# A change to a kernel

A Trainium2 kernel in raw Bass. Each change is traced through the code before it is run; then its result is given, and at the end why.

## The kernel

This version passes the check below. Parts that the changes do not touch are left out, as marked.

~~~python
from contextlib import ExitStack
import numpy as np
import concourse.bass as bass
from concourse import mybir
BATCH, FEATS, DIM = 2048, 26, 128
HID1, HID2 = 512, 256
ONEHOT = [4, 6, 7, 9, 10, 15, 17, 19, 22]
VECS = FEATS + 1
PAIRS = VECS * (VECS - 1) // 2
KT, KP = 3, 126
GATHERED = [f for f in range(FEATS) if f not in ONEHOT]
TILES = 16
P = 128
LATE_SPLIT = 3
FIRST_ORDER = list(range(len(ONEHOT) - LATE_SPLIT, len(ONEHOT))) + list(range(len(ONEHOT) - LATE_SPLIT))
def pair_blocks():
    blocks, at = [], 0
    for c0, n in [(0, 2)] + [(c, 3) for c in range(2, VECS - 1, 3)]:
        width = max(c0 + n, 3)
        blocks.append((c0, n, width, at))
        at += n * width
    assert at == KT * KP
    return blocks
def order():
    return [f + 1 for f in GATHERED] + [f + 1 for f in ONEHOT] + [0]
def place(v):
    return order().index(v)
def pair_row(u, v):
    u, v = min(u, v), max(u, v)
    if u == 0:
        return P + v - 1
    return P + FEATS + (u - 1) * FEATS - u * (u - 1) // 2 + v - u - 1
def build(nc, dense_t, ids, ids_t, tables, weights, y):
    fp32, fp32r, i32 = mybir.dt.float32, mybir.dt.float32r, mybir.dt.int32
    ALU, ACT = mybir.AluOpType, mybir.ActivationFunctionType
    TD = 2
    STEPS = TILES // TD
    DS = TD * P
    RP = 125
    NH, NG = len(ONEHOT), len(GATHERED)
    CH = [tables[f].shape[0] // RP for f in ONEHOT]
    CH_AT = [sum(CH[:n]) for n in range(NH)]
    CH_MAX = max(CH)
    assert all(tables[f].shape[0] == RP * c and c % 2 == 0 for f, c in zip(ONEHOT, CH))
    PER = 2
    PACKS = PER * NH
    HP = PACKS // TD
    PW = CH_MAX // PER
    TWO = 2
    PAIRED = PER * TWO
    SPREADS = STEPS * NH // TWO
    RING = 6
    RAWS = 5
    SPLIT_AT_FIRST = NH - LATE_SPLIT
    PARTS = 2
    FG = 4
    GROUPS = (NG + FG - 1) // FG
    M1, M2 = HID1 // P, HID2 // P
    GC = VECS - 1
    HALF = 16
    BL = 32
    ROWS_AT_FIRST = {3: 0, 6: 1, 9: 2, 12: 3, 13: 4}
    ROWS_AFTER = {2: 0, 4: 1, 5: 2, 7: 3, 8: 4}
    TURN_AFTER = RING + 1
    LATE_LAYER1_AFTER = 3
    PAIRS_AFTER = 6
    X_AFTER = 7
    LATE_LOW_AT = {2 * n: SPLIT_AT_FIRST + n for n in range(LATE_SPLIT)}
    SUM_AFTER = 5
    VEC_USES = GROUPS + 2
    STEP_USES = TD + M1 + M2 + 1
    def table_at(d, q):
        return q if d else FIRST_ORDER[q]
    def rows_at(tile, j):
        return VEC_USES * tile + j
    def gram_at(tile, h):
        return VEC_USES * tile + GROUPS + h
    def turn_at(tile):
        d = tile // TD
        if d == STEPS - 1:
            return last_layer1_at(M1) + 1 if tile % TD else STEP_USES * d
        return STEP_USES * d + 1 if tile % TD else max(STEP_USES * d - M2 - 1, 0)
    def layer1_at(d, m):
        return STEP_USES * d + TD + m
    def layer2_at(d, m):
        return STEP_USES * (d + 1) - M2 + m - (d == STEPS - 2)
    def layer3_at(d):
        return STEP_USES * (d + 1) - (d == STEPS - 2)
    def last_layer1_at(m):
        return STEP_USES * (STEPS - 1) + 1 + m
    def last_layer2_at(t, m):
        return last_layer1_at(M1) + (t * (M2 + 2) + m if t else 2 * m)
    def last_layer3_at(t):
        return last_layer2_at(1, M2) if t else last_layer2_at(1, 0) - 1
    def group(j):
        return GATHERED[FG * j:FG * (j + 1)]
    ids_v = ids.rearrange("(p t) f -> p t f", t=TILES)
    ctx = ExitStack()
    with ctx:
        def sb(name, shape, dt=fp32):
            return ctx.enter_context(nc.sbuf_tensor(name, shape, dt))
        def bank(name):
            return ctx.enter_context(nc.psum_tensor(name, [P, 512], fp32))
        def sem(name):
            return ctx.enter_context(nc.semaphore(name))
        ids_all = sb("ids_all", [P, TILES, FEATS], i32)
        rows = sb("rows", [P, TD, NG, DIM])
        xT = sb("xT", [P, 2, DS])
        vecT = sb("vecT", [P, 2, DS, VECS])
        parts = sb("parts", [RP, PARTS, sum(CH), DIM], fp32r)
        onehot = sb("onehot", [RP, RING, PW, DS], fp32r)
        idsT = sb("idsT", [P, TWO * DS], fp32r)
        ids_i = vecT[:, 0, 0:(TWO * DS + VECS - 1) // VECS, :].rearrange("k s v -> k (s v)")[:, 0:TWO * DS].bitcast(i32)
        lines = sb("lines", [97, 2 * DS])
        y_quad = [lines[32 * q:32 * q + 1, :] for q in range(STEPS // 2)]
        pick = sb("pick", [P, SPREADS], fp32r)
        ident = sb("ident", [P, P])
        heights = sorted(set(CH))
        row_i = {c: sb(f"row_i{c}", [RP, c], i32) for c in heights}
        row_f = {c: sb(f"row_f{c}", [RP, c]) for c in heights}
        late_len = max(TD * KT * KP + KT * DS + 2 * BL * GC + (M1 + M2) * DS, RAWS * CH_MAX * DIM)
        late = sb("late", [P, late_len])
        raw = [late[0:RP, n * CH_MAX * DIM:(n + 1) * CH_MAX * DIM] for n in range(RAWS)]
        at = 0
        def late_view(n):
            nonlocal at
            at += n
            return late[:, at - n:at]
# ... lines 129 to 134 left out
        w_all = sb("w_all", [P, weights.shape[1] - HID1])
# ... lines 136 to 138 left out
        w2_at = (1 + KT) * HID1
        w2_sb = w_all[:, w2_at:w2_at + M1 * HID2].rearrange("p (k n) -> p k n", k=M1)
        small = w2_at + M1 * HID2
        w3_sb = w_all[:, small:small + M2]
        b1_sb = w_all[:, small + M2:small + M2 + M1]
        b2_sb = w_all[:, small + M2 + M1:small + 2 * M2 + M1]
        uncut = [w_all[0:RP, n * CH_MAX * DIM:(n + 1) * CH_MAX * DIM] for n in range(LATE_SPLIT)]
        def part(k, n):
            return parts[:, k, CH_AT[n]:CH_AT[n] + CH[n], :].rearrange("p c d -> p (c d)")
        vec_bank = [bank(f"vec_bank{n}") for n in range(2)]
        work = ctx.enter_context(nc.psum_tensor("work", [P, 2, 512], fp32))
        work_bank = [work[:, n, :] for n in range(2)]
        whole = work[0:RP, :, :].rearrange("p n m -> p (n m)")
        sum_bank = [bank(f"sum_bank{n}") for n in range(2)]
# ... lines 153 to 156 left out
        whole_loaded = [sem(f"whole_loaded{n}") for n in range(LATE_SPLIT)]
        whole_copied = sem("whole_copied")
# ... lines 159 to 161 left out
        gathered = [[sem(f"gathered{t}_{n}") for n in range(GROUPS)] for t in range(TD)]
# ... lines 163 to 165 left out
        high_set, low_set = sem("high_set"), sem("low_set")
        w1x_summed = sem("w1x_summed")
        vec_filled, vec_drained = sem("vec_filled"), sem("vec_drained")
        work_filled, work_drained = sem("work_filled"), sem("work_drained")
        last_filled, last_drained = sem("last_filled"), sem("last_drained")
        sum_drained = sem("sum_drained")
        id_filled = sem("id_filled")
        x_copied = sem("x_copied")
# ... lines 174 to 178 left out
        def _(sp):
            sp.dma_start(ids_all[:], ids_v).then_inc(ids_loaded, 16)
            sp.dma_start(ids_i, ids_t).then_inc(ids_t_loaded, 16)
            def load_table(n, dst, loaded):
                src = tables[ONEHOT[n]].rearrange("(p c) d -> p (c d)", c=CH[n])
                sp.dma_start(dst[0:120, :], src[0:120, :]).then_inc(loaded, 16)
                sp.dma_start(dst[120:RP, :], src[120:RP, :]).then_inc(loaded, 16)
            def load_x(d):
                if d >= 2:
                    sp.wait_ge(work_filled, layer1_at(d - 2, M1 - 1) + 1)
                sp.dma_start(xT[:, d % 2, :], dense_t[:, d * DS:(d + 1) * DS]).then_inc(x_loaded[d % 2], 16)
            for n in range(LATE_SPLIT):
                load_table(SPLIT_AT_FIRST + n, uncut[n], whole_loaded[n])
            for n in range(SPLIT_AT_FIRST):
                if n >= RAWS:
                    sp.wait_ge(low_set, n - RAWS + 1)
                load_table(n, raw[n % RAWS][:, 0:CH[n] * DIM], raw_loaded[n])
            load_x(0)
            load_x(1)
            sp.wait_ge(low_set, NH)
            sp.dma_start(w_all[:], weights[:, HID1:]).then_inc(weights_loaded, 16)
            sp.dma_start(w1x2, weights[:, 0:HID1]).then_inc(w1x2_loaded, 16)
            for d in range(2, STEPS):
                load_x(d)
            for q in range(STEPS // 2):
                d = 2 * q + 1
                sp.wait_ge(work_drained, (layer3_at(d) if d < STEPS - 1 else last_layer3_at(TD - 1)) + 1)
                sp.dma_start(y.rearrange("(p q t) o -> q p (t o)", p=P, q=STEPS // 2)[q:q + 1],
                             y_quad[q].rearrange("o (p t) -> o p t", p=P)).then_inc(y_stored, 16)
            sp.wait_ge(y_stored, 16 * (STEPS // 2))
        @block.gpsimd
        def _(pool):
            nc.gpsimd.memset(ident[:], 0.0).then_inc(ident_zero, 1)
            for c in heights:
                nc.gpsimd.iota(row_i[c][:], pattern=[[1, c]], base=0, channel_multiplier=c
                               ).then_inc(rows_numbered, 1)
            pool.wait_ge(ident_zero, 1)
            nc.gpsimd.affine_select(out=ident[:], in_=ident[:], compare_op=ALU.not_equal, fill=1.0, base=0,
                                    pattern=[[-1, P]], channel_multiplier=1).then_inc(ident_set, 1)
            pool.wait_ge(ids_loaded, 16)
            for tile in range(TILES):
                for j in range(GROUPS):
                    if tile >= TD:
                        pool.wait_ge(vec_filled, rows_at(tile - TD, j) + 1)
                    for n, f in enumerate(group(j)):
                        nc.gpsimd.indirect_dma_start(
                            rows[:, tile % TD, FG * j + n, :], None, tables[f],
                            bass.IndirectOffsetOnAxis(ids_all[:, tile, f:f + 1], 0)
                        ).then_inc(gathered[tile % TD][j], 16)
        @block.vector
        def _(dve):
            dve.wait_ge(rows_numbered, len(heights))
            for c in heights:
                nc.vector.tensor_copy(row_f[c][:], row_i[c][:]).then_inc(row_f_set, 1)
            def set_low(n):
                dve.wait_ge(raw_loaded[n], 32)
                dve.wait_ge(high_set, n + 1)
                nc.vector.tensor_tensor(part(1, n), raw[n % RAWS][:, 0:CH[n] * DIM], part(0, n).bitcast(fp32),
                                        ALU.subtract).then_inc(low_set, 1)
            def set_late_low(n):
                dve.wait_ge(high_set, n + 1)
                dve.wait_ge(whole_copied, n - SPLIT_AT_FIRST + 1)
                nc.vector.tensor_tensor(part(1, n), whole[:, 0:CH[n] * DIM], part(0, n).bitcast(fp32),
                                        ALU.subtract).then_inc(low_set, 1)
            def set_pack(d, p):
                n = table_at(d, p // PER)
                width = CH[n] // PER
                c0 = (p % PER) * width
                use = PACKS * d + p
                pair, half = (NH * d + p // PER) // TWO, (NH * d + p // PER) % TWO
                if use % PAIRED == 0:
                    dve.wait_ge(id_filled, pair + 1)
                if use >= RING:
                    dve.wait_ge(pack_done, use - RING + 1)
                numbers = row_f[CH[n]][:, c0:c0 + width]
                got = id_bank[pair % 2][0:RP, half * DS:(half + 1) * DS]
                nc.vector.tensor_tensor(
                    onehot[:, use % RING, 0:width, :],
                    bass.AP(got.tensor, got.offset, [got.ap[0], [0, width], [1, DS]]),
                    bass.AP(numbers.tensor, numbers.offset, [numbers.ap[0], [1, width], [0, DS]]),
                    ALU.is_equal).then_inc(pack_set, 1)
            def turn(tile):
                dve.wait_ge(vec_drained, gram_at(tile, 1) + 1)
                if tile:
                    dve.wait_ge(pairs_set, tile)
                nc.vector.transpose(turned.rearrange("p c i -> p (c i)"),
                                    dots.rearrange("p i c -> p c i")).then_inc(tile_turned, 1)
                if tile >= TD:
                    dve.wait_ge(work_filled, turn_at(tile - TD) + 1)
                dve.wait_ge(tile_turned, tile + 1)
                for c0, n, width, m0 in pair_blocks():
                    last = nc.vector.tensor_copy(
                        pairs[:, tile % TD, m0:m0 + n * width].rearrange("p (c i) -> p c i", i=width),
                        turned[:, c0:c0 + n, 0:width])
                last.then_inc(pairs_set, 1)
            dve.wait_ge(ident_set, 1)
            nc.vector.tensor_copy(pick[:], ident[:, 0:SPREADS]).then_inc(pick_set, 1)
            dve.wait_ge(ids_t_loaded, 16)
            nc.vector.tensor_copy(idsT[:], ids_i).then_inc(ids_cast, 1)
            dve.wait_ge(row_f_set, len(heights))
            for q in range(NH):
                for p in range(PER * q, PER * (q + 1)):
                    set_pack(0, p)
                if table_at(0, q) < SPLIT_AT_FIRST:
                    set_low(table_at(0, q))
            for tile in range(TILES):
                d, t = tile // TD, tile % TD
                for k in range(HP):
                    if tile == 0 and k in LATE_LOW_AT:
                        set_late_low(LATE_LOW_AT[k])
                    if d + 1 < STEPS:
                        set_pack(d + 1, HP * t + k)
                    if k == TURN_AFTER:
                        turn(tile)
                    if tile == 1 and k == SUM_AFTER:
                        dve.wait_ge(weights_loaded, 16)
                        dve.wait_ge(w1x2_loaded, 16)
                        nc.vector.tensor_tensor(w1x, w1x, w1x2, ALU.add).then_inc(w1x_summed, 1)
        @block.scalar
        def _(act):
            def set_high(n):
                act.wait_ge(raw_loaded[n], 32)
                nc.scalar.copy(part(0, n), raw[n % RAWS][:, 0:CH[n] * DIM]).then_inc(high_set, 1)
            def set_late_high(n):
                act.wait_ge(whole_loaded[n - SPLIT_AT_FIRST], 32)
                nc.scalar.copy(part(0, n), uncut[n - SPLIT_AT_FIRST]).then_inc(high_set, 1)
            def copy_whole(n):
                if n > SPLIT_AT_FIRST:
                    act.wait_ge(low_set, n)
                nc.scalar.copy(whole[:, 0:CH[n] * DIM], uncut[n - SPLIT_AT_FIRST]).then_inc(whole_copied, 1)
            def copy_x(d):
                act.wait_ge(x_loaded[d % 2], 16 * (d // 2 + 1))
                if d >= 2:
                    act.wait_ge(vec_filled, gram_at(TD * (d - 2) + TD - 1, 1) + 1)
                nc.scalar.copy(vecT[:, d % 2, :, place(0)], xT[:, d % 2, :]).then_inc(x_copied, 1)
            def drain_sum(d, q):
                use, n = NH * d + q, table_at(d, q)
                if q == 0 and d >= 2:
                    act.wait_ge(vec_filled, gram_at(TD * (d - 2) + TD - 1, 1) + 1)
                act.wait_ge(pack_done, PER * use + PER)
                nc.scalar.copy(vecT[:, d % 2, :, place(ONEHOT[n] + 1)], sum_bank[use % 2][:, 0:DS]
                               ).then_inc(sum_drained, 1)
            def drain_rows(tile, j):
                use = rows_at(tile, j)
                d, t = tile // TD, tile % TD
                n = len(group(j))
                spot = place(group(j)[0] + 1)
                act.wait_ge(vec_filled, use + 1)
                nc.scalar.copy(vecT[:, d % 2, t * P:(t + 1) * P, spot:spot + n].rearrange("d s v -> d v s"),
                               vec_bank[use % 2][:, 0:n * P].rearrange("d (v s) -> d v s", s=P)
                               ).then_inc(vec_drained, 1)
            def drain_gram(tile, h):
                use = gram_at(tile, h)
                if h == 0 and tile:
                    act.wait_ge(tile_turned, tile)
                act.wait_ge(vec_filled, use + 1)
                nc.scalar.copy(dots[:, h * HALF:(h + 1) * HALF, :],
                               vec_bank[use % 2][:, 0:HALF * GC].rearrange("p (i f) -> p i f", f=GC)
                               ).then_inc(vec_drained, 1)
            def drain_pairs(tile):
                use = turn_at(tile)
                act.wait_ge(work_filled, use + 1)
                nc.scalar.copy(pairsT[0:KP, :, tile % TD * P:(tile % TD + 1) * P],
                               work_bank[use % 2][0:KP, 0:KT * P].rearrange("m (b s) -> m b s", b=KT)
                               ).then_inc(work_drained, 1)
            def drain_unit(use, h, m, b, s0, ns):
                if use == layer1_at(0, 0):
                    act.wait_ge(weights_loaded, 16)
                act.wait_ge(work_filled, use + 1)
                nc.scalar.activation(h[:, m, s0:s0 + ns], work_bank[use % 2][:, 0:ns], ACT.Relu,
                                     bias=b[:, m:m + 1]).then_inc(work_drained, 1)
            def drain_layer1(d, m):
                drain_unit(layer1_at(d, m), h1, m, b1_sb, 0, DS)
            def drain_layer2(d, m):
                drain_unit(layer2_at(d, m), h2, m, b2_sb, 0, DS)
            def drain_y(use, d, t0, nt):
                act.wait_ge(work_filled, use + 1)
                at_t = d % 2 * TD + t0
                nc.scalar.copy(y_quad[d // 2].rearrange("o (p t) -> o t p", p=P)[:, at_t:at_t + nt, :],
                               work_bank[use % 2][0:1, 0:nt * P].rearrange("o (t p) -> o t p", t=nt)
                               ).then_inc(work_drained, 1)
            for p in range(PACKS):
                if p % PER == 0 and 1 <= p // PER <= SPLIT_AT_FIRST:
                    set_high(p // PER - 1)
                if p == PER * (NH - 2):
                    set_late_high(SPLIT_AT_FIRST)
                    copy_whole(SPLIT_AT_FIRST)
                if p == PER * (NH - 1):
                    set_late_high(SPLIT_AT_FIRST + 1)
                if p % PER == PER - 1:
                    drain_sum(0, p // PER)
                if p == PACKS // 2:
                    copy_x(0)
                if p in ROWS_AT_FIRST:
                    drain_rows(0, ROWS_AT_FIRST[p])
            copy_whole(SPLIT_AT_FIRST + 1)
            def drain_table(d, p):
                if d < STEPS and p % PER == PER - 1:
                    drain_sum(d, p // PER)
            for tile in range(TILES - 2):
                d, t = tile // TD, tile % TD
                for h in range(2):
                    drain_gram(tile, h)
                    if t == 0 and d:
                        drain_layer1(d - 1, 1 + h)
                    if t == 1 and d and h == 0:
                        drain_layer2(d - 1, 1)
                    if t == 1 and d and h == 1:
                        drain_y(layer3_at(d - 1), d - 1, 0, TD)
                    drain_table(d + 1, HP * t + h)
                    if tile == 0 and h + 2 < LATE_SPLIT:
                        copy_whole(SPLIT_AT_FIRST + h + 2)
                        set_late_high(SPLIT_AT_FIRST + h + 2)
                for k in range(2, HP):
                    drain_table(d + 1, HP * t + k)
                    if k in ROWS_AFTER:
                        drain_rows(tile + 1, ROWS_AFTER[k])
                    if t == 0 and d and k == LATE_LAYER1_AFTER:
                        drain_layer1(d - 1, M1 - 1)
                    if k == PAIRS_AFTER:
                        drain_pairs(tile)
# ... lines 400 to 405 left out
            def drain_last1(m):
                drain_unit(last_layer1_at(m), h1, m, b1_sb, 0, P)
            def drain_last2(t, m):
                drain_unit(last_layer2_at(t, m), h2, m, b2_sb, t * P, P)
            def drain_last_y(t):
                drain_y(last_layer3_at(t), STEPS - 1, t, 1)
# ... lines 412 to 422 left out
            drain_pairs(TILES - 2)
            drain_rows(TILES - 1, 2)
            drain_rows(TILES - 1, 3)
            drain_last1(0)
            drain_rows(TILES - 1, 4)
            drain_last1(1)
            drain_gram(TILES - 1, 0)
            drain_last1(2)
# ... lines 431 to 435 left out
            for m in range(M1):
                act.wait_ge(last_filled, m + 1)
                nc.scalar.activation(h1[:, m, P:DS], last_bank[m][:, 0:P], ACT.Relu, bias=b1_sb[:, m:m + 1]
                                     ).then_inc(last_drained, 1)
# ... lines 440 to 444 left out
        def _(pe):
            def spread_ids(pair):
                if pair >= SPREADS:
                    return
                if pair >= 2:
                    pe.wait_ge(pack_set, PAIRED * (pair - 1))
                row = pick[:, pair:pair + 1]
                nc.tensor.matmul(id_bank[pair % 2][:], bass.AP(row.tensor, row.offset, [row.ap[0], [0, P]]),
                                 idsT[:], start=True, stop=True).then_inc(id_filled, 1)
            def lookup(d, p):
                q = p // PER
                n = table_at(d, q)
                width = CH[n] // PER
                c0 = (p % PER) * width
                use, into = PACKS * d + p, NH * d + q
                at_once = d == 0 and n >= SPLIT_AT_FIRST
                if p % PER == 0 and at_once:
                    pe.wait_ge(whole_loaded[n - SPLIT_AT_FIRST], 32)
                elif p % PER == 0 and (d == 0 or d == 1 and n >= SPLIT_AT_FIRST):
                    pe.wait_ge(high_set, n + 1)
                    pe.wait_ge(low_set, n + 1)
                if p % PER == 0 and into >= 2:
                    pe.wait_ge(sum_drained, into - 1)
                pe.wait_ge(pack_set, use + 1)
                for c in range(width):
                    first, final = p % PER == 0 and c == 0, p % PER == PER - 1 and c == width - 1
                    into_sum, hot = sum_bank[into % 2][:, 0:DS], onehot[:, use % RING, c, :]
                    if at_once:
                        last = nc.tensor.matmul(into_sum, uncut[n - SPLIT_AT_FIRST][:, (c0 + c) * DIM:(c0 + c + 1) * DIM],
                                                hot.bitcast(fp32), start=first, stop=final)
                        continue
                    for k in range(PARTS):
                        last = nc.tensor.matmul(into_sum, parts[:, k, CH_AT[n] + c0 + c, :], hot,
                                                start=first and k == 0, stop=final and k == PARTS - 1)
                last.then_inc(pack_done, 1)
            def free_vec(use):
                if use >= 2:
                    pe.wait_ge(vec_drained, use - 1)
            def transpose_rows(tile, j):
                into = rows_at(tile, j)
                pe.wait_ge(gathered[tile % TD][j], 16 * len(group(j)) * (tile // TD + 1))
                free_vec(into)
                for n in range(len(group(j))):
                    last = nc.tensor.transpose(vec_bank[into % 2][:, n * P:(n + 1) * P],
                                               rows[:, tile % TD, FG * j + n, :], ident[:])
                last.then_inc(vec_filled, 1)
            def gram(tile, h):
                into = gram_at(tile, h)
                d, t = tile // TD, tile % TD
                if h == 0:
                    pe.wait_ge(sum_drained, NH * (d + 1))
                    pe.wait_ge(x_copied, d + 1)
                    pe.wait_ge(vec_drained, rows_at(tile, GROUPS - 1) + 1)
                free_vec(into)
                for i in range(HALF):
                    for j in range(4):
                        s = t * P + BL * j + h * HALF + i
                        last = nc.tensor.matmul(vec_bank[into % 2][BL * j:BL * j + GC, i * GC:(i + 1) * GC],
                                                vecT[:, d % 2, s, 0:GC], vecT[:, d % 2, s, 1:VECS],
                                                start=True, stop=True)
                last.then_inc(vec_filled, 1)
            def free_work(use):
                if use >= 2:
                    pe.wait_ge(work_drained, use - 1)
            def transpose_pairs(tile):
                use = turn_at(tile)
                pe.wait_ge(pairs_set, tile + 1)
                free_work(use)
                for b in range(KT):
                    last = nc.tensor.transpose(work_bank[use % 2][0:KP, b * P:(b + 1) * P],
                                               pairs[:, tile % TD, b * KP:(b + 1) * KP], ident[:])
                last.then_inc(work_filled, 1)
            def unit1(use, d, m, s0, ns):
                free_work(use)
                cols, out = slice(m * P, (m + 1) * P), work_bank[use % 2][:, 0:ns]
                nc.tensor.matmul(out, w1x[:, cols], xT[:, d % 2, s0:s0 + ns], start=True, stop=False)
                if m == 0:
                    pe.wait_ge(work_drained, use)
                for b in range(KT):
                    last = nc.tensor.matmul(out, w1p[:, b, cols], pairsT[0:KP, b, s0:s0 + ns],
                                            start=False, stop=(b == KT - 1))
                last.then_inc(work_filled, 1)
            def unit2(use, m, s0, ns):
                free_work(use)
                if m == 0:
                    pe.wait_ge(work_drained, use)
                for b in range(M1):
                    last = nc.tensor.matmul(work_bank[use % 2][:, 0:ns], w2_sb[:, b, m * P:(m + 1) * P],
                                            h1[:, b, s0:s0 + ns], start=(b == 0), stop=(b == M1 - 1))
                last.then_inc(work_filled, 1)
            def unit3(use, s0, ns):
                pe.wait_ge(work_drained, use)
                for b in range(M2):
                    last = nc.tensor.matmul(work_bank[use % 2][0:1, 0:ns], w3_sb[:, b:b + 1], h2[:, b, s0:s0 + ns],
                                            start=(b == 0), stop=(b == M2 - 1))
                last.then_inc(work_filled, 1)
            def layer1(d, m):
                unit1(layer1_at(d, m), d, m, 0, DS)
            def layer2(d, m):
                unit2(layer2_at(d, m), m, 0, DS)
            def layer3(d):
                unit3(layer3_at(d), 0, DS)
            def table_step(d, p):
                if d == STEPS:
                    return
                if (PACKS * d + p) % PAIRED == PAIRED - 1:
                    spread_ids((NH * d + p // PER) // TWO + 2)
                lookup(d, p)
            pe.wait_ge(pick_set, 1)
            pe.wait_ge(ids_cast, 1)
            spread_ids(0)
            spread_ids(1)
            pe.wait_ge(ident_set, 1)
            for p in range(PACKS):
                table_step(0, p)
                if p in ROWS_AT_FIRST:
                    transpose_rows(0, ROWS_AT_FIRST[p])
            for tile in range(TILES - 2):
                d, t = tile // TD, tile % TD
                for h in range(2):
                    gram(tile, h)
                    if t == 0 and d:
                        layer1(d - 1, 1 + h)
                    if t == 1 and d and h == 0:
                        layer2(d - 1, 1)
                    if t == 1 and d and h == 1:
                        layer3(d - 1)
                    table_step(d + 1, HP * t + h)
                for k in range(2, HP):
                    table_step(d + 1, HP * t + k)
                    if k in ROWS_AFTER:
                        transpose_rows(tile + 1, ROWS_AFTER[k])
                    if t == 0 and d and k == LATE_LAYER1_AFTER:
                        layer1(d - 1, M1 - 1)
                    if k == PAIRS_AFTER:
                        transpose_pairs(tile)
                if t == 0 and d:
                    layer2(d - 1, 0)
                if t == 1:
                    if d == 0:
                        pe.wait_ge(w1x_summed, 1)
                    layer1(d, 0)
            def last1(m):
                unit1(last_layer1_at(m), STEPS - 1, m, 0, P)
            def last2(t, m, drained, first):
                use = last_layer2_at(t, m)
                free_work(use)
                for b in range(M1):
                    if m == 0:
                        pe.wait_ge(drained, first + b + 1)
                    last = nc.tensor.matmul(work_bank[use % 2][:, 0:P], w2_sb[:, b, m * P:(m + 1) * P],
                                            h1[:, b, t * P:(t + 1) * P], start=(b == 0), stop=(b == M1 - 1))
                last.then_inc(work_filled, 1)
            def last3(t):
                use = last_layer3_at(t)
                free_work(use)
                for b in range(M2):
                    pe.wait_ge(work_drained, last_layer2_at(t, b) + 1)
                    last = nc.tensor.matmul(work_bank[use % 2][0:1, 0:P], w3_sb[:, b:b + 1],
                                            h2[:, b, t * P:(t + 1) * P], start=(b == 0), stop=(b == M2 - 1))
                last.then_inc(work_filled, 1)
# ... lines 606 to 617 left out
            transpose_rows(TILES - 1, 2)
            transpose_rows(TILES - 1, 3)
            last1(0)
            transpose_rows(TILES - 1, 4)
            last1(1)
            gram(TILES - 1, 0)
            last1(2)
# ... lines 625 to 631 left out
            last2(0, 1, work_drained, last_layer1_at(0))
            pe.wait_ge(work_drained, turn_at(TILES - 1) + 1)
            for m in range(M1):
                for b in range(KT):
# ... lines 636 to 642 left out
def kernel(**inputs):
# ... lines 644 to 647 left out
    def add(name, a):
        a = np.ascontiguousarray(a)
        arrays[f"in_{name}"] = a
        aps[name] = nc.dram_tensor(f"in_{name}", a.shape, mybir.dt.from_np(a.dtype), kind="ExternalInput").ap()
    dense, ids = np.asarray(inputs["r_dense_features"]), np.asarray(inputs["ids"])
    add("dense_t", dense.reshape(P, TILES, DIM).transpose(2, 1, 0).reshape(DIM, BATCH))
    add("ids", ids)
    ids_t = ids.reshape(P, TILES // 2, 2, FEATS)[..., ONEHOT].transpose(1, 3, 2, 0)
    ids_t = np.concatenate([ids_t[0:1][:, FIRST_ORDER], ids_t[1:]])
    ids_t = ids_t.reshape(TILES // 2 * len(ONEHOT) // 2, 4 * P)
    add("ids_t", np.concatenate([ids_t, np.zeros((P - ids_t.shape[0], 4 * P), ids_t.dtype)]))
    for f in range(FEATS):
        add(f"tbl_{f}", inputs[f"tbl_{f}"])
    w1, w2, w3 = (np.asarray(inputs[f"W_top{n}"]) for n in (1, 2, 3))
    by_pair = np.zeros((KT * KP, HID1), w1.dtype)
    for c0, n, width, m0 in pair_blocks():
# ... lines 664 to 673 left out
    y = nc.dram_tensor("out_y", (BATCH, 1), mybir.dt.float32, kind="ExternalOutput").ap()
# ... lines 675 to 677 left out
~~~

## The check

Each version is built for the chip and then run in the instruction-level simulator with its race detector on. The run must end, and the outputs must be finite and agree with the reference within bounds. A version can fail by a data race, a semaphore race, a deadlock, NaN or inf, wrong values, a read of memory that it has not written, or a refusal by the build. The simulator fills memory that was never written with NaN and refuses most reads of bytes that still belong to an earlier tile.

## Change 1, to the kernel above

~~~diff
--- before.py
+++ after.py
@@ -8,11 +8,20 @@
 VECS = FEATS + 1
 PAIRS = VECS * (VECS - 1) // 2
 KT, KP = 3, 126
-GATHERED = [f for f in range(FEATS) if f not in ONEHOT]
+SOMETIMES = 0
+GATHERED = [f for f in range(FEATS) if f not in ONEHOT and f != SOMETIMES] + [SOMETIMES]
 TILES = 16
 P = 128
-LATE_SPLIT = 3
-FIRST_ORDER = list(range(len(ONEHOT) - LATE_SPLIT, len(ONEHOT))) + list(range(len(ONEHOT) - LATE_SPLIT))
+STEPS = TILES // 2
+LOOKED_UP = ONEHOT + [SOMETIMES]
+TEN_STEPS = [3, 5, 7]
+LATE_SPLIT = 4
+SPLIT_AT_FIRST = len(LOOKED_UP) - LATE_SPLIT
+def step_tables(d):
+    always = list(range(len(ONEHOT)))
+    if d == 0:
+        return always[SPLIT_AT_FIRST:] + always[:SPLIT_AT_FIRST]
+    return always + ([len(ONEHOT)] if d in TEN_STEPS else [])
 def pair_blocks():
     blocks, at = [], 0
     for c0, n in [(0, 2)] + [(c, 3) for c in range(2, VECS - 1, 3)]:
@@ -34,27 +43,26 @@
     fp32, fp32r, i32 = mybir.dt.float32, mybir.dt.float32r, mybir.dt.int32
     ALU, ACT = mybir.AluOpType, mybir.ActivationFunctionType
     TD = 2
-    STEPS = TILES // TD
+    SLOTS = 3
     DS = TD * P
     RP = 125
-    NH, NG = len(ONEHOT), len(GATHERED)
-    CH = [tables[f].shape[0] // RP for f in ONEHOT]
-    CH_AT = [sum(CH[:n]) for n in range(NH)]
+    NT, NG = len(LOOKED_UP), len(GATHERED)
+    CH = [tables[f].shape[0] // RP for f in LOOKED_UP]
+    CH_AT = [sum(CH[:n]) for n in range(NT)]
     CH_MAX = max(CH)
-    assert all(tables[f].shape[0] == RP * c and c % 2 == 0 for f, c in zip(ONEHOT, CH))
+    assert all(tables[f].shape[0] == RP * c and c % 2 == 0 for f, c in zip(LOOKED_UP, CH))
     PER = 2
-    PACKS = PER * NH
-    HP = PACKS // TD
+    NH = [len(step_tables(d)) for d in range(STEPS)]
     PW = CH_MAX // PER
     TWO = 2
     PAIRED = PER * TWO
-    SPREADS = STEPS * NH // TWO
+    SPREADS = -(-sum(NH) // TWO)
     RING = 6
-    RAWS = 5
-    SPLIT_AT_FIRST = NH - LATE_SPLIT
+    RAWS = 4
     PARTS = 2
     FG = 4
     GROUPS = (NG + FG - 1) // FG
+    assert FG * (GROUPS - 1) == NG - 1
     M1, M2 = HID1 // P, HID2 // P
     GC = VECS - 1
     HALF = 16
@@ -67,14 +75,25 @@
     X_AFTER = 7
     LATE_LOW_AT = {2 * n: SPLIT_AT_FIRST + n for n in range(LATE_SPLIT)}
     SUM_AFTER = 5
-    VEC_USES = GROUPS + 2
     STEP_USES = TD + M1 + M2 + 1
     def table_at(d, q):
-        return q if d else FIRST_ORDER[q]
+        return step_tables(d)[q]
+    def sum_at(d, q):
+        return sum(NH[:d]) + q
+    def pack_at(d, p):
+        return PER * sum_at(d, 0) + p
+    def half_packs(d):
+        return PER * NH[d] // TD if d < STEPS else PER * NH[0] // TD
+    def groups(tile):
+        return GROUPS - (tile // TD in TEN_STEPS)
     def rows_at(tile, j):
-        return VEC_USES * tile + j
+        return sum(groups(n) + 2 for n in range(tile)) + j
     def gram_at(tile, h):
-        return VEC_USES * tile + GROUPS + h
+        return rows_at(tile, groups(tile)) + h
+    def same_rows(tile, j):
+        return [n for n in range(tile % TD, tile, TD) if j < groups(n)]
+    def slot(tile):
+        return tile % SLOTS
     def turn_at(tile):
         d = tile // TD
         if d == STEPS - 1:
@@ -103,10 +122,13 @@
             return ctx.enter_context(nc.psum_tensor(name, [P, 512], fp32))
         def sem(name):
             return ctx.enter_context(nc.semaphore(name))
+        def step_vec(d, v):
+            first, second = (vecT[:, slot(TD * d + t), :, v:v + 1] for t in range(TD))
+            return bass.AP(first.tensor, first.offset, [first.ap[0], [second.offset - first.offset, TD], [VECS, P]])
         ids_all = sb("ids_all", [P, TILES, FEATS], i32)
         rows = sb("rows", [P, TD, NG, DIM])
         xT = sb("xT", [P, 2, DS])
-        vecT = sb("vecT", [P, 2, DS, VECS])
+        vecT = sb("vecT", [P, SLOTS, P, VECS])
         parts = sb("parts", [RP, PARTS, sum(CH), DIM], fp32r)
         onehot = sb("onehot", [RP, RING, PW, DS], fp32r)
         idsT = sb("idsT", [P, TWO * DS], fp32r)
@@ -118,7 +140,7 @@
         heights = sorted(set(CH))
         row_i = {c: sb(f"row_i{c}", [RP, c], i32) for c in heights}
         row_f = {c: sb(f"row_f{c}", [RP, c]) for c in heights}
-        late_len = max(TD * KT * KP + KT * DS + 2 * BL * GC + (M1 + M2) * DS, RAWS * CH_MAX * DIM)
+        late_len = max(TD * KT * KP + KT * DS + 2 * BL * GC + (M1 + M2) * DS, (RAWS + 1) * CH_MAX * DIM)
         late = sb("late", [P, late_len])
         raw = [late[0:RP, n * CH_MAX * DIM:(n + 1) * CH_MAX * DIM] for n in range(RAWS)]
         at = 0
@@ -142,7 +164,8 @@
         w3_sb = w_all[:, small:small + M2]
         b1_sb = w_all[:, small + M2:small + M2 + M1]
         b2_sb = w_all[:, small + M2 + M1:small + 2 * M2 + M1]
-        uncut = [w_all[0:RP, n * CH_MAX * DIM:(n + 1) * CH_MAX * DIM] for n in range(LATE_SPLIT)]
+        uncut = [w_all[0:RP, n * CH_MAX * DIM:(n + 1) * CH_MAX * DIM] for n in range(LATE_SPLIT - 1)]
+        uncut.append(late[0:RP, RAWS * CH_MAX * DIM:(RAWS + 1) * CH_MAX * DIM])
         def part(k, n):
             return parts[:, k, CH_AT[n]:CH_AT[n] + CH[n], :].rearrange("p c d -> p (c d)")
         vec_bank = [bank(f"vec_bank{n}") for n in range(2)]
@@ -180,22 +203,24 @@
             sp.dma_start(ids_all[:], ids_v).then_inc(ids_loaded, 16)
             sp.dma_start(ids_i, ids_t).then_inc(ids_t_loaded, 16)
             def load_table(n, dst, loaded):
-                src = tables[ONEHOT[n]].rearrange("(p c) d -> p (c d)", c=CH[n])
+                src = tables[LOOKED_UP[n]].rearrange("(p c) d -> p (c d)", c=CH[n])
                 sp.dma_start(dst[0:120, :], src[0:120, :]).then_inc(loaded, 16)
                 sp.dma_start(dst[120:RP, :], src[120:RP, :]).then_inc(loaded, 16)
             def load_x(d):
                 if d >= 2:
                     sp.wait_ge(work_filled, layer1_at(d - 2, M1 - 1) + 1)
                 sp.dma_start(xT[:, d % 2, :], dense_t[:, d * DS:(d + 1) * DS]).then_inc(x_loaded[d % 2], 16)
-            for n in range(LATE_SPLIT):
+            for n in range(LATE_SPLIT - 1):
                 load_table(SPLIT_AT_FIRST + n, uncut[n], whole_loaded[n])
             for n in range(SPLIT_AT_FIRST):
                 if n >= RAWS:
                     sp.wait_ge(low_set, n - RAWS + 1)
                 load_table(n, raw[n % RAWS][:, 0:CH[n] * DIM], raw_loaded[n])
-            load_x(0)
+                if n == RAWS - 1:
+                    load_x(0)
+            load_table(NT - 1, uncut[LATE_SPLIT - 1], whole_loaded[LATE_SPLIT - 1])
             load_x(1)
-            sp.wait_ge(low_set, NH)
+            sp.wait_ge(low_set, NT)
             sp.dma_start(w_all[:], weights[:, HID1:]).then_inc(weights_loaded, 16)
             sp.dma_start(w1x2, weights[:, 0:HID1]).then_inc(w1x2_loaded, 16)
             for d in range(2, STEPS):
@@ -217,9 +242,9 @@
                                     pattern=[[-1, P]], channel_multiplier=1).then_inc(ident_set, 1)
             pool.wait_ge(ids_loaded, 16)
             for tile in range(TILES):
-                for j in range(GROUPS):
+                for j in range(groups(tile)):
                     if tile >= TD:
-                        pool.wait_ge(vec_filled, rows_at(tile - TD, j) + 1)
+                        pool.wait_ge(vec_filled, rows_at(same_rows(tile, j)[-1], j) + 1)
                     for n, f in enumerate(group(j)):
                         nc.gpsimd.indirect_dma_start(
                             rows[:, tile % TD, FG * j + n, :], None, tables[f],
@@ -244,8 +269,8 @@
                 n = table_at(d, p // PER)
                 width = CH[n] // PER
                 c0 = (p % PER) * width
-                use = PACKS * d + p
-                pair, half = (NH * d + p // PER) // TWO, (NH * d + p // PER) % TWO
+                use = pack_at(d, p)
+                pair, half = sum_at(d, p // PER) // TWO, sum_at(d, p // PER) % TWO
                 if use % PAIRED == 0:
                     dve.wait_ge(id_filled, pair + 1)
                 if use >= RING:
@@ -276,18 +301,18 @@
             dve.wait_ge(ids_t_loaded, 16)
             nc.vector.tensor_copy(idsT[:], ids_i).then_inc(ids_cast, 1)
             dve.wait_ge(row_f_set, len(heights))
-            for q in range(NH):
+            for q in range(NH[0]):
                 for p in range(PER * q, PER * (q + 1)):
                     set_pack(0, p)
                 if table_at(0, q) < SPLIT_AT_FIRST:
                     set_low(table_at(0, q))
             for tile in range(TILES):
                 d, t = tile // TD, tile % TD
-                for k in range(HP):
+                for k in range(half_packs(d + 1)):
                     if tile == 0 and k in LATE_LOW_AT:
                         set_late_low(LATE_LOW_AT[k])
                     if d + 1 < STEPS:
-                        set_pack(d + 1, HP * t + k)
+                        set_pack(d + 1, half_packs(d + 1) * t + k)
                     if k == TURN_AFTER:
                         turn(tile)
                     if tile == 1 and k == SUM_AFTER:
@@ -308,23 +333,22 @@
                 nc.scalar.copy(whole[:, 0:CH[n] * DIM], uncut[n - SPLIT_AT_FIRST]).then_inc(whole_copied, 1)
             def copy_x(d):
                 act.wait_ge(x_loaded[d % 2], 16 * (d // 2 + 1))
-                if d >= 2:
-                    act.wait_ge(vec_filled, gram_at(TD * (d - 2) + TD - 1, 1) + 1)
-                nc.scalar.copy(vecT[:, d % 2, :, place(0)], xT[:, d % 2, :]).then_inc(x_copied, 1)
+                if d:
+                    act.wait_ge(vec_filled, gram_at(TD * (d - 1), 1) + 1)
+                nc.scalar.copy(step_vec(d, place(0)), xT[:, d % 2, :].rearrange("p (t s) -> p t s", t=TD)).then_inc(x_copied, 1)
             def drain_sum(d, q):
-                use, n = NH * d + q, table_at(d, q)
-                if q == 0 and d >= 2:
-                    act.wait_ge(vec_filled, gram_at(TD * (d - 2) + TD - 1, 1) + 1)
+                use, n = sum_at(d, q), table_at(d, q)
+                if q == 0 and d:
+                    act.wait_ge(vec_filled, gram_at(TD * (d - 1), 1) + 1)
                 act.wait_ge(pack_done, PER * use + PER)
-                nc.scalar.copy(vecT[:, d % 2, :, place(ONEHOT[n] + 1)], sum_bank[use % 2][:, 0:DS]
-                               ).then_inc(sum_drained, 1)
+                nc.scalar.copy(step_vec(d, place(LOOKED_UP[n] + 1)),
+                               sum_bank[use % 2][:, 0:DS].rearrange("p (t s) -> p t s", t=TD)).then_inc(sum_drained, 1)
             def drain_rows(tile, j):
                 use = rows_at(tile, j)
-                d, t = tile // TD, tile % TD
                 n = len(group(j))
                 spot = place(group(j)[0] + 1)
                 act.wait_ge(vec_filled, use + 1)
-                nc.scalar.copy(vecT[:, d % 2, t * P:(t + 1) * P, spot:spot + n].rearrange("d s v -> d v s"),
+                nc.scalar.copy(vecT[:, slot(tile), :, spot:spot + n].rearrange("d s v -> d v s"),
                                vec_bank[use % 2][:, 0:n * P].rearrange("d (v s) -> d v s", s=P)
                                ).then_inc(vec_drained, 1)
             def drain_gram(tile, h):
@@ -357,17 +381,17 @@
                 nc.scalar.copy(y_quad[d // 2].rearrange("o (p t) -> o t p", p=P)[:, at_t:at_t + nt, :],
                                work_bank[use % 2][0:1, 0:nt * P].rearrange("o (t p) -> o t p", t=nt)
                                ).then_inc(work_drained, 1)
-            for p in range(PACKS):
+            for p in range(PER * NH[0]):
                 if p % PER == 0 and 1 <= p // PER <= SPLIT_AT_FIRST:
                     set_high(p // PER - 1)
-                if p == PER * (NH - 2):
+                if p == PER * (NH[0] - 2):
                     set_late_high(SPLIT_AT_FIRST)
                     copy_whole(SPLIT_AT_FIRST)
-                if p == PER * (NH - 1):
+                if p == PER * (NH[0] - 1):
                     set_late_high(SPLIT_AT_FIRST + 1)
                 if p % PER == PER - 1:
                     drain_sum(0, p // PER)
-                if p == PACKS // 2:
+                if p == NH[0]:
                     copy_x(0)
                 if p in ROWS_AT_FIRST:
                     drain_rows(0, ROWS_AT_FIRST[p])
@@ -385,13 +409,13 @@
                         drain_layer2(d - 1, 1)
                     if t == 1 and d and h == 1:
                         drain_y(layer3_at(d - 1), d - 1, 0, TD)
-                    drain_table(d + 1, HP * t + h)
+                    drain_table(d + 1, half_packs(d + 1) * t + h)
                     if tile == 0 and h + 2 < LATE_SPLIT:
                         copy_whole(SPLIT_AT_FIRST + h + 2)
                         set_late_high(SPLIT_AT_FIRST + h + 2)
-                for k in range(2, HP):
-                    drain_table(d + 1, HP * t + k)
-                    if k in ROWS_AFTER:
+                for k in range(2, half_packs(d + 1)):
+                    drain_table(d + 1, half_packs(d + 1) * t + k)
+                    if k in ROWS_AFTER and ROWS_AFTER[k] < groups(tile + 1):
                         drain_rows(tile + 1, ROWS_AFTER[k])
                     if t == 0 and d and k == LATE_LAYER1_AFTER:
                         drain_layer1(d - 1, M1 - 1)
@@ -424,7 +448,8 @@
             drain_rows(TILES - 1, 2)
             drain_rows(TILES - 1, 3)
             drain_last1(0)
-            drain_rows(TILES - 1, 4)
+            if groups(TILES - 1) == GROUPS:
+                drain_rows(TILES - 1, 4)
             drain_last1(1)
             drain_gram(TILES - 1, 0)
             drain_last1(2)
@@ -456,11 +481,11 @@
                 n = table_at(d, q)
                 width = CH[n] // PER
                 c0 = (p % PER) * width
-                use, into = PACKS * d + p, NH * d + q
+                use, into = pack_at(d, p), sum_at(d, q)
                 at_once = d == 0 and n >= SPLIT_AT_FIRST
                 if p % PER == 0 and at_once:
                     pe.wait_ge(whole_loaded[n - SPLIT_AT_FIRST], 32)
-                elif p % PER == 0 and (d == 0 or d == 1 and n >= SPLIT_AT_FIRST):
+                elif p % PER == 0 and (d == 0 or d == 1 and n >= SPLIT_AT_FIRST or d == TEN_STEPS[0] and n == NT - 1):
                     pe.wait_ge(high_set, n + 1)
                     pe.wait_ge(low_set, n + 1)
                 if p % PER == 0 and into >= 2:
@@ -482,7 +507,7 @@
                     pe.wait_ge(vec_drained, use - 1)
             def transpose_rows(tile, j):
                 into = rows_at(tile, j)
-                pe.wait_ge(gathered[tile % TD][j], 16 * len(group(j)) * (tile // TD + 1))
+                pe.wait_ge(gathered[tile % TD][j], 16 * len(group(j)) * (len(same_rows(tile, j)) + 1))
                 free_vec(into)
                 for n in range(len(group(j))):
                     last = nc.tensor.transpose(vec_bank[into % 2][:, n * P:(n + 1) * P],
@@ -490,17 +515,16 @@
                 last.then_inc(vec_filled, 1)
             def gram(tile, h):
                 into = gram_at(tile, h)
-                d, t = tile // TD, tile % TD
                 if h == 0:
-                    pe.wait_ge(sum_drained, NH * (d + 1))
-                    pe.wait_ge(x_copied, d + 1)
-                    pe.wait_ge(vec_drained, rows_at(tile, GROUPS - 1) + 1)
+                    pe.wait_ge(sum_drained, sum_at(tile // TD + 1, 0))
+                    pe.wait_ge(x_copied, tile // TD + 1)
+                    pe.wait_ge(vec_drained, rows_at(tile, groups(tile) - 1) + 1)
                 free_vec(into)
                 for i in range(HALF):
                     for j in range(4):
-                        s = t * P + BL * j + h * HALF + i
+                        s = BL * j + h * HALF + i
                         last = nc.tensor.matmul(vec_bank[into % 2][BL * j:BL * j + GC, i * GC:(i + 1) * GC],
-                                                vecT[:, d % 2, s, 0:GC], vecT[:, d % 2, s, 1:VECS],
+                                                vecT[:, slot(tile), s, 0:GC], vecT[:, slot(tile), s, 1:VECS],
                                                 start=True, stop=True)
                 last.then_inc(vec_filled, 1)
             def free_work(use):
@@ -547,15 +571,15 @@
             def table_step(d, p):
                 if d == STEPS:
                     return
-                if (PACKS * d + p) % PAIRED == PAIRED - 1:
-                    spread_ids((NH * d + p // PER) // TWO + 2)
+                if pack_at(d, p) % PAIRED == PAIRED - 1:
+                    spread_ids(sum_at(d, p // PER) // TWO + 2)
                 lookup(d, p)
             pe.wait_ge(pick_set, 1)
             pe.wait_ge(ids_cast, 1)
             spread_ids(0)
             spread_ids(1)
             pe.wait_ge(ident_set, 1)
-            for p in range(PACKS):
+            for p in range(PER * NH[0]):
                 table_step(0, p)
                 if p in ROWS_AT_FIRST:
                     transpose_rows(0, ROWS_AT_FIRST[p])
@@ -569,10 +593,10 @@
                         layer2(d - 1, 1)
                     if t == 1 and d and h == 1:
                         layer3(d - 1)
-                    table_step(d + 1, HP * t + h)
-                for k in range(2, HP):
-                    table_step(d + 1, HP * t + k)
-                    if k in ROWS_AFTER:
+                    table_step(d + 1, half_packs(d + 1) * t + h)
+                for k in range(2, half_packs(d + 1)):
+                    table_step(d + 1, half_packs(d + 1) * t + k)
+                    if k in ROWS_AFTER and ROWS_AFTER[k] < groups(tile + 1):
                         transpose_rows(tile + 1, ROWS_AFTER[k])
                     if t == 0 and d and k == LATE_LAYER1_AFTER:
                         layer1(d - 1, M1 - 1)
@@ -618,7 +642,8 @@
             transpose_rows(TILES - 1, 2)
             transpose_rows(TILES - 1, 3)
             last1(0)
-            transpose_rows(TILES - 1, 4)
+            if groups(TILES - 1) == GROUPS:
+                transpose_rows(TILES - 1, 4)
             last1(1)
             gram(TILES - 1, 0)
             last1(2)
@@ -652,9 +677,9 @@
     dense, ids = np.asarray(inputs["r_dense_features"]), np.asarray(inputs["ids"])
     add("dense_t", dense.reshape(P, TILES, DIM).transpose(2, 1, 0).reshape(DIM, BATCH))
     add("ids", ids)
-    ids_t = ids.reshape(P, TILES // 2, 2, FEATS)[..., ONEHOT].transpose(1, 3, 2, 0)
-    ids_t = np.concatenate([ids_t[0:1][:, FIRST_ORDER], ids_t[1:]])
-    ids_t = ids_t.reshape(TILES // 2 * len(ONEHOT) // 2, 4 * P)
+    by_table = ids.reshape(P, STEPS, 2, FEATS)[..., LOOKED_UP].transpose(1, 3, 2, 0)
+    ids_t = np.concatenate([by_table[d, step_tables(d)].reshape(-1, 2 * P) for d in range(STEPS)])
+    ids_t = np.concatenate([ids_t, np.zeros((len(ids_t) % 2, 2 * P), ids_t.dtype)]).reshape(-1, 4 * P)
     add("ids_t", np.concatenate([ids_t, np.zeros((P - ids_t.shape[0], 4 * P), ids_t.dtype)]))
     for f in range(FEATS):
         add(f"tbl_{f}", inputs[f"tbl_{f}"])
~~~

### Trace

1. Hunks in order.
- Constants: `SOMETIMES = 0` moves to the end of `GATHERED`; `LOOKED_UP` has ten tables; `TEN_STEPS = [3, 5, 7]`; `LATE_SPLIT` 3 to 4; `step_tables` replaces `FIRST_ORDER`.
- Sizes: `SLOTS = 3`, `NT`, a list `NH`, `RAWS` 5 to 4, `SPREADS`.
- Index helpers: `sum_at`, `pack_at`, `half_packs`, `groups`, `rows_at`, `gram_at`, `same_rows`, `slot`.
- `step_vec`; `vecT` becomes `[P, 3, P, VECS]`; `parts` grows by one table; `late_len`; a fourth `uncut` in `late`.
- SP: table loads, place of `load_x(0)`, `low_set` limit. Pool: gather loop and wait.
- DVE: `set_pack` indices and loop lengths.
- ACT: `copy_x`, `drain_sum`, `drain_rows`, loops, optional row drain.
- PE: `lookup`, `transpose_rows`, `gram`, `table_step`, loops.
- Host: `ids_t`.

2. Counts. `NH` = 9,9,9,10,9,10,9,10, sum 75. `SPREADS` = 38. The host makes 75 rows of 256, adds one zero row, and reshapes to 38 rows of 512. `step_tables(0)` is [6,7,8,0..5], the old first order. Each `(d, q)` row sits at `sum_at(d, q)`, which is what `set_pack` splits into `pair` and `half`. The second half of pair 37 is never read, because the last pack is 149. This closes.

3. Do id spreads keep ahead when a step starts on an odd sum? Step 3 starts at sum 27, pack 54; step 4 at sum 37, pack 74. `set_pack` waits when `use % PAIRED == 0`, a global number, and pair i+2 is spread at pack 4i+3. Pack 72 needs pair 18, spread at pack 67. The overwrite waits `pack_set, PAIRED * (pair - 1)`, so for pair 18 it waits 68, and packs 64..67 were the readers of pair 16. Bank 0 is free then. The last spread is pair 37 at pack 143; pack 147 asks for 38 and returns. Closed.

4. Gathers. `NG` = 17, `GROUPS` = 5, group 4 is `[0]`, and 4*4 == 16 meets the assert. Tiles 6, 7, 10, 11, 14, 15 have four groups. Tile 8, j=4: `same_rows` = [0,2,4]; Pool waits for tile 4's transpose, PE waits `gathered[0][4]` at 16*1*4 = 64, with three earlier increments of 16. Tile 6, j=3 has [0,2,4], wait 16*4*4 = 256. One tile's gathers of a group never overlap those of the group's previous tile on the same semaphore, and PE waits for their total, so the semaphore counts are unambiguous. In a ten step, column `place(1)` = 16 comes from `drain_sum(d, 9)` instead, through `place(LOOKED_UP[n] + 1)`.

5. Vector bank uses. `rows_at(6,0)` = 42, `gram_at(6,0)` = 46, `rows_at(7,0)` = 48. PE issues in this order and ACT drains in it, with `free_vec` waiting for use-1. Tile 15 has j = 0..3; the printed guards drop j=4 on both engines. The calls for rows 0 and 1 of tile 15 are in left-out lines, unchanged by the diff. `gram` waits through `groups(tile) - 1`, hence row 3. Closed on printed lines.

6. Can a `vecT` slot be overwritten too soon? Step d+1 uses slots (2d+2)%3 and 2d%3. The former held tile 2d-1, the latter tile 2d. `drain_sum` at q=0 and `copy_x` wait `gram_at(TD * (d - 1), 1) + 1`, tile 2d's last gram in those terms; tile 2d-1's gram was issued earlier, and the Trainium skill's TensorE page says matmuls complete in program order. Step 1: slots 2 and 0, gram of tile 0 finished, while tile 1 stays in slot 1. Step 7: tiles 14 and 15 in slots 2 and 0, tile 13 in slot 1. `drain_rows(tile + 1)` targets tile-2's slot, after `drain_gram(tile, 1)` on ACT. No live slot is touched.

7. Does that new wait hang ACT? `drain_sum(d+1,0)` comes at h=1, p=1, after `drain_gram(2d,1)`. Its gram is already finished. The initial `drain_sum(0,0)` has no wait. `copy_x` for later steps is called in left-out lines, so its place is not seen.

8. `step_vec` steps: for step 1 the slot difference is -2*128*27 = -6912 elements; for step 2 it is +3456. Is the negative one legal? Partition dimension is `first.ap[0]`, later dimensions stay in the row, and both slots are inside the tensor. The Trainium skill says the step field is 16 bit, and -6912 fits a signed 16-bit value. The write is fp32 into SBUF by ACT. A builder's treatment of negative steps is not shown, which leaves a little risk.

9. `ids_i` takes 19 sample rows of slot 0, 513 elements, within the 128. It is read before `ids_cast`; every first write of slot 0 depends on a lookup or transpose issued after PE waits `ids_cast`, except `copy_x(0)`, which follows `drain_sum(0,3)` on ACT. Safe.

10. Raw buffers: loads 4 and 5 wait `low_set` 1 and 2 and reuse raw 0 and 1. DVE reaches `set_low(0)` after packs 6, 7 (`pack_done` 2) and `set_low(1)` after packs 8, 9. ACT needs raw 4 at p=10 and raw 5 at p=12. ACT set `high_set` 1 and 2 at p=2 and 4. No cycle.

11. Fourth late table. ACT: `high_set` reaches 8 at p=16; tile 0, h=0 does `copy_whole(8)`, high 9; h=1 does `copy_whole(9)`, high 10. DVE: low(6), (7), (8), (9) at k=0,2,4,6. `copy_whole(9)` waits `low_set` 9, reached at k=4 after packs 18..21, which need `pack_done` at most 17-1 = 16. Before it ACT runs `drain_sum(1,0)`, needing packs 18, 19, set before k=2. Low(9) at k=6 then waits for copy 4. No cycle.

12. Are the work banks free of `whole` in time? `transpose_pairs(0)` waits `pairs_set` 1, from `turn(0)` at k=7, after low(9) at k=6 on the DVE FIFO. `pairs_set` rises on the last DVE copy of `turn(0)`, and that increment covers DVE's earlier instructions, so the PSUM read is finished. `weights` load waits `low_set` 10, which follows `whole_copied` 4 and `high_set` 10; the PE readers of `uncut` finished before gram 0.

13. `uncut[3]` is `late[4*CH_MAX*DIM : 5*CH_MAX*DIM]`. Which view shares it? With CH_MAX 8 this is 4096..5120. The view lines are left out; in the order of the `late_len` terms, pairs, pairsT, dots and turned end at 3188 and h1, h2 follow. Those are first written after ACT's reads of `uncut[3]`. Only dots, written at h=0, would hurt, and the printed sum places it lower, without proving so.

14. Space: `vecT` falls 55296 to 41472 bytes, -13824; `parts` grows 1024 per CH, at most 8192 at CH 8; `pick` +8; `late` unchanged. Net -5624. Table 0 must have the maximal CH for the full `uncut` copy; its shape is not printed.

15. First split use of table 9 is d=3, where `lookup` waits `high_set` and `low_set` 10. Tail: `half_packs(8)` = 9, so `TURN_AFTER` = 7 is reached for tiles 14 and 15. Ten-pack halves cover p 0..19.

16. Nothing fails on the printed lines. The riskiest access is `drain_sum` writing two of three slots; `act.wait_ge(vec_filled, gram_at(TD * (d - 1), 1) + 1)` closes it. Remaining doubts are the hidden layout of `late`, the negative step and table 0's height. The forecast is a pass.

Verdict before the run: it passes the check (chance of passing: 80 in 100).

### Result

The version failed with a data race.

~~~text
RaceCondition: Single-core race (core 0)
READ(late) without proper synchronization with prior op WRITE(late) that updates whole_loaded3 to 16, but this READ only waited on whole_loaded3 >= 0. The prior op is SDMA packets on HWDGE queue of SP (qSPDynamicHW) engines 0,1,2,3,4,5,6,7,8,9,10,11,12,13,14 (#21 on engine 0).
Prior Instruction I-75 :  SP DMACopy out=[dt.float32@late_set+4096:[[5120, 120], [1, 1024]]] in=[dt.float32@in_tbl_0_set:[[1024, 120], [1, 1024]]] queue=qSPDynamicHW mode=Copy oob_is_err=True cce_op=AluOpType.bypass single_packet=False ant_dge_precooked=True  update:S[whole_loaded3]+=16
Current Instruction I-1631 : ACT TensorCopy wait:S[low_set]>=9 out=[dt.float32@work_set:[[1024, 125], [1, 1024]]] in=[dt.float32@late_set+4096:[[5120, 125], [1, 1024]]]  update:S[whole_copied]++1
~~~

## Trying a fix

The message pairs SP's load I-75 of `in_tbl_0` into `late` at 4096 with ACT's copy I-1631 from there into `work`. That copy is `copy_whole(9)`: it waits `low_set` 9, never `whole_loaded3`. In tile 0 at h=1 it precedes `set_late_high(9)`, the first printed wait on that semaphore. For tables 6 to 8 ACT's `drain_sum(0, q)` waits `pack_done`, which follows PE's `whole_loaded` wait in `lookup`. Table 9 is absent from `step_tables(0)`, so `LATE_SPLIT = 4` with `LOOKED_UP` gives a late table no such chain. `low_set` 9 covers tables 0 to 8 only. A repair must order the copy after both load pieces, count 32. A wait inside `copy_whole` serves every call, whatever precedes it; other printed readers of `uncut` already wait.

~~~diff
--- before.py
+++ after.py
@@ -329,4 +329,5 @@
                 nc.scalar.copy(part(0, n), uncut[n - SPLIT_AT_FIRST]).then_inc(high_set, 1)
             def copy_whole(n):
+                act.wait_ge(whole_loaded[n - SPLIT_AT_FIRST], 32)
                 if n > SPLIT_AT_FIRST:
                     act.wait_ge(low_set, n)
~~~

Both pieces of table 9 now land before ACT reads `uncut[3]`. SP issues that load after its wait for `low_set` 2, which DVE reaches during step 0, so the new wait closes no cycle. No space or count changes. The message shows 1024 elements per row for table 0, which supports `CH` 8. Remaining risk lies in the hidden `late` views, the calls of `copy_x`, and the negative slot step, which this early stop may have hidden. Chance of passing: 85 in 100.

The patched version passed the check.

The run confirms that the added wait closes the reported race and that no second fault was hidden behind it in this check; the patched version was not run on a chip. The patch cures the fault and gives up no part of the change. The wait orders nothing new for tables 6 to 8, whose loads were already waited for; for table 9 it adds only the order that the copy needs. The printed code shows no other read of `uncut` that lacks this order.

## Why change 1 failed

The deciding rule is on the Trainium skill's DMA page: data has landed only once the full increment has arrived, here 16 from each of two DMAs. Before the change table 8, copied ahead of its own `set_late_high`, was covered by its step 0 lookup. A chip has no such order for table 9 either. A late load would put stale bytes in `whole`, so `part(1, 9)` and the lookups of steps 3, 5 and 7 would be wrong.

The trace in hindsight. Step 11 is where the gap lies. It lists "`copy_whole(9)` waits `low_set` 9" and "h=1 does `copy_whole(9)`, high 10", then tests only for a cycle. It never asks what orders the load into `uncut[3]` before that copy. Step 13 looked at the same bytes for a later overwrite, and step 12 at the release of `whole` and of the `uncut` buffers that the weights overwrite, but neither looked at the arrival of `uncut[3]`. Step 16's "Nothing fails on the printed lines" is therefore false, and its list of remaining doubts leaves this load out.

The printed code and the trace together held the answer. Step 2 had already written that step 0 is [6,7,8,0..5], which leaves table 9 without the lookup that covers a late table. SP issues the load after `low_set` 2, but that bounds its start, not its completion.

Step 14's open question about table 0's height is answered by the message: 1024 elements per partition, so eight chunks. The patched version passed, so the doubts about the negative slot step and the hidden layout of `late` turned up no fault in this check.

To carry over. When a buffer joins a list whose readers were ordered after its DMA through another engine's use of it, check that the new member has that use too; otherwise find a wait for the full completion count that is ordered before each of its reads.
